# A change to a kernel

A Trainium2 kernel in raw Bass. Each change is traced through the code before it is run; then its result is given, and at the end why.

## The inputs

From the reference program:

~~~python
kernel_name = 'mk_hybrid_d1_jaxref_r8_65fd55'
~~~

The reference program's inputs, by name, type and shape:

~~~text
L0_attn_a_x: float32 [4, 1024, 128]
L0_attn_a_conv_w: float32 [128, 1, 4]
L0_attn_a_conv_b: float32 [128]
L0_attn_a_qk_w: float32 [256, 128]
L0_attn_a_v_w: float32 [256, 128]
L0_attn_a_g_w: float32 [256, 128]
L0_attn_a_g_b: float32 [256]
L0_attn_a_o_w: float32 [128, 256]
L0_attn_a_ln_g: float32 [128]
L0_attn_a_ln_b: float32 [128]
L0_attn_a_freqs: float32 [16, 16]
L0_attn_a_gamma: float32 [16, 1, 1]
L0_attn_b_Wq: float32 [128, 128]
L0_attn_b_Wk: float32 [128, 128]
L0_attn_b_Wv: float32 [128, 128]
L0_attn_b_Wo: float32 [128, 128]
L0_ffn_wqkv: float32 [2, 128, 1536]
L0_ffn_q_scale: float32 [2, 64]
L0_ffn_k_scale: float32 [2, 64]
L0_ffn_wo: float32 [2, 512, 128]
L0_ffn_ln_g: float32 [2, 128]
L0_ffn_ln_b: float32 [2, 128]
L0_ffn_w1: float32 [2, 128, 682]
L0_ffn_b1: float32 [2, 682]
L0_ffn_w2: float32 [2, 341, 128]
L0_ffn_b2: float32 [2, 128]
~~~

## The kernel

This version passes the check below. Parts that the changes do not touch are left out, as marked.

~~~python
import math
from contextlib import ExitStack
import concourse.bass as bass
from concourse import mybir
P = 128
NB, T = 4, 1024
NT = T // P
PAD = 4
EPS = 1e-5
F32 = mybir.dt.float32
BF16 = mybir.dt.bfloat16
ALU = mybir.AluOpType
ACT = mybir.ActivationFunctionType
AX_X = mybir.AxisListType.X
DEPTH = 2
NH, DH = 8, 64
INNER = NH * DH
NPAIR = NH // 2
WIN = 64
# ... lines 20 to 23 left out
QUAD = 4
NQ = NH // QUAD
NSTEP = NB * NQ
LAG = 3
PR = 4
CT = 2
TABLES = 1 + 10 * CT + 2
BH, BD = 16, 8
BG = 4
# ... lines 33 to 38 stand in the diff
    def at(self, g, k):
        return g * self.per + (self.credit + k)
def allocators(nc, ctx, prefix):
    def sb(name, shape, dt=F32):
        return ctx.enter_context(nc.sbuf_tensor(prefix + name, shape, dt))
    def ps(name, shape, dt=F32):
        return ctx.enter_context(nc.psum_tensor(prefix + name, shape, dt))
    def sem(name):
        return nc.alloc_semaphore(prefix + name)
    return sb, ps, sem
class Norm:
    def __init__(self, sem, keep, chunks, banks, dst, rs, sq):
        self.keep, self.chunks, self.banks = keep, chunks, banks
        self.dst, self.rs, self.sq = dst, rs, sq
# ... lines 53 to 75 left out
    def scalar(self, act):
        for c in range(self.chunks + 1):
            if c < self.chunks:
# ... lines 79 to 81 left out
                act.activation(self.sq[:, c % 2, :], self.dst(c), ACT.Square).then_inc(self.s_squared, 1)
            if c >= 1:
                v = c - 1
                act.wait_ge(self.s_var, v + 1)
                act.activation(self.rs(v), self.banks[2 + v % 2][:, :], ACT.Ln,
                               bias=self.keep["eps"][:, :]).then_inc(self.s_ln, 1)
        for c in range(self.chunks):
            act.wait_ge(self.s_ln, self.chunks)
            act.activation(self.rs(c), self.rs(c), ACT.Exp, scale=-0.5).then_inc(self.s_rstd, 1)
# ... lines 91 to 98 left out
def half_columns(buffer, pad=0):
    return lambda c: buffer[:, c // 2, pad + c % 2 * 512:pad + (c % 2 + 1) * 512]
def ffn_stage(nc, d, keep, stage):
    X, ident = keep["X"], keep["ident"]
    with nc.cleanup_on_exit(), ExitStack() as ctx:
        sb, ps, sem = allocators(nc, ctx, f"ffn{stage}_")
# ... lines 105 to 107 left out
        Wo = sb("Wo", [P, NPAIR, P])
# ... lines 109 to 112 left out
        QS = sb("QS", [P, 2, DH])
        rope = sb("rope", [P, 2, NT, 2, DH])
# ... lines 115 to 117 left out
        SQ = sb("SQ", [P, 2, NH, DH])
# ... lines 119 to 122 left out
        T1 = sb("T1", [P, 2, 2, NH, DH])
# ... lines 124 to 129 left out
        NM = sb("NM", [P, PR, QUAD])
        DEN = sb("DEN", [P, PR, QUAD])
        RDEN = sb("RDEN", [P, PR, QUAD])
        PB = sb("PB", [P, PR, QUAD, P])
        PT = sb("PT", [P, 2, QUAD, P])
# ... lines 135 to 142 left out
        norm = Norm(sem, keep, NB * T // 512, [proj_ps[0], proj_ps[1], score_ps[0], score_ps[1]],
                    dst=half_columns(Y[:, 0], PAD), rs=half_columns(U, PAD),
                    sq=T1[:, 0, :, :, :].rearrange("p c h k -> p c (h k)"))
        s_const, s_attn_w, s_mlp_w, s_zero, s_pads, s_scaled, s_added = (
            sem(n) for n in ("const", "attn_w", "mlp_w", "zero", "pads", "scaled", "added"))
        s_half = sem("half")
        count = lambda name, per, credit=0: Count(sem(name), per, credit)
# ... lines 150 to 158 left out
        scores, negmax, probs = count("scores", NSTEP, NSTEP), count("negmax", NSTEP), count("probs", NSTEP, 2)
        rden, normed = count("rden", NSTEP), count("normed", NSTEP)
# ... lines 161 to 169 left out
        PROJ_USE = [("q", 2), ("k", 2), ("v", 2), ("qt", 1), ("kt", 1)]
# ... lines 171 to 175 left out
        def wait_proj_bank(pe, kind, b, g):
            step, place = divmod(proj_use(kind, b) - 2, len(PROJ_USE))
            was, ahead = PROJ_USE[place]
# ... lines 179 to 190 left out
        def groups(eng, enter, attention, quad, mlp, mlp_at=MLP_AT):
# ... lines 192 to 236 left out
        def cols(t, late=0):
# ... lines 238 to 240 left out
        def _(sp):
# ... lines 242 to 257 left out
        def _(pe):
# ... lines 259 to 268 left out
            def attention(name, n, g, t, l):
                if name in ("proj_qk", "proj_v"):
# ... lines 271 to 274 left out
                    for c, kind in ((0, "q"), (1, "k")) if name == "proj_qk" else ((2, "v"),):
                        wait_proj_bank(pe, kind, b, g)
                        done = v_proj if kind == "v" else qk_proj
# ... lines 278 to 616 left out
def attn_a_stage(nc, d, keep):
    X, ident = keep["X"], keep["ident"]
    with nc.cleanup_on_exit(), ExitStack() as ctx:
        sb, ps, sem = allocators(nc, ctx, "attn_a_")
        XIN = sb("XIN", [P, NB * NT, P])
        XN = sb("XN", [P, NB, PAD + T])
        Wq, Wv, Wg = sb("Wq", [P, CT, P]), sb("Wv", [P, CT, P]), sb("Wg", [P, CT, P])
        Wo = sb("Wo", [P, CT, P])
# ... lines 625 to 635 left out
        ones = sb("ones", [P, T])
        shift = sb("shift", [P, 1])
        XC = sb("XC", [P, T])
        SQ = sb("SQ", [P, T])
# ... lines 640 to 646 left out
        RS = sb("RS", [P, NB, T])
        bank = [ps(f"bank{i}", [P, 512]) for i in range(8)]
# ... lines 649 to 655 left out
        s_x, s_w, s_xt, s_xe, s_zero, s_tab, s_gp, s_trig, s_sin, s_gamma, s_angle = (
            sem(n) for n in ("x", "w", "xt", "xe", "zero", "tab", "gp", "trig", "sin", "gamma", "angle"))
        count = lambda name, per, credit=0: Count(sem(name), per, credit)
# ... lines 659 to 661 left out
        q_ready, kcos, decayed, av, avg, summed, scaled, out_ready = (
            count(n, 1, 1) for n in ("q_ready", "kcos", "decayed", "av", "avg", "summed", "scaled", "out_ready"))
        conv = count("conv", 4)
        o_mm, o_read = count("o_mm", 1, 1), count("o_read", 1, 1)
        s_gained, s_added = sem("gained"), sem("added")
# ... lines 667 to 669 left out
        def _(sp):
# ... lines 671 to 676 left out
        def _(pool):
# ... lines 678 to 697 left out
        def _(pe):
# ... lines 699 to 740 left out
        def _(act):
# ... lines 742 to 751 left out
            def halves(dst, banks, func, **more):
# ... lines 753 to 772 left out
        def _(dve):
# ... lines 774 to 803 left out
            for c in range(CT):
                ang_c = cos[:, c, :]
                def done(ins):
                    nonlocal k
                    k += 1
                    ins.then_inc(s_trig, 1)
                    dve.wait_ge(s_trig, k)
# ... lines 811 to 828 left out
            with dve.Fori(0, NB) as b:
# ... lines 830 to 843 left out
                for c in range(CT):
# ... lines 845 to 848 left out
                    dve.tensor_tensor(Q[:, PAD:PAD + T], RAW[:, :], RN[:, :], ALU.mult).then_inc(q_ready.sem, 1)
# ... lines 850 to 863 left out
                    dve.tensor_tensor(A[:, :], A[:, :], G[:, :], ALU.mult).then_inc(avg.sem, 1)
# ... lines 865 to 868 left out
                    dve.tensor_tensor(M[:, :], M[:, :], rdecay[:, c, :], ALU.mult).then_inc(scaled.sem, 1)
                    dve.wait_ge(scaled.sem, scaled.at(n, 1))
# ... lines 871 to 873 left out
                    dve.tensor_tensor(OUT[:, c, :], M[:, :], Q[:, PAD:PAD + T], ALU.mult).then_inc(out_ready.sem, 1)
# ... lines 875 to 878 left out
                last.then_inc(o_read.sem, 1)
            end.vector(dve)
            for c in range(end.chunks):
                dve.wait_ge(end.s_out, c + 1)
                x = X[:, c * 512:(c + 1) * 512]
                dve.scalar_tensor_tensor(out=x, in0=end.dst(c), scalar=lg[:, 0:1], in1=x,
                                         op0=ALU.mult, op1=ALU.add).then_inc(s_gained, 1)
                dve.wait_ge(s_gained, c + 1)
                dve.tensor_scalar(x, x, lb[:, :], None, ALU.add).then_inc(s_added, 1)
            dve.wait_ge(s_added, end.chunks)
def wait(eng, sem, value):
    if not isinstance(value, int) or value > 0:
        eng.wait_ge(sem, value)
def attn_b_stage(nc, d, keep):
    X = keep["X"]
    with nc.cleanup_on_exit(), ExitStack() as ctx:
        sb, ps, sem = allocators(nc, ctx, "attn_b_")
        XN = sb("XN", [P, NB, T])
        XB = sb("XB", [P, T])
        W = sb("W", [P, 4, P])
        Wv, Wo = sb("Wv", [P, P]), sb("Wo", [P, P])
        rope = sb("rope", [P, 4, T])
        causal = sb("causal", [P, 2, P], BF16)
# ... lines 902 to 960 stand in the diff
                work(b)
        def chunk_keys(i, c):
            return c * 512, min((c + 1) * 512, (i + 1) * P)
        block = ctx.enter_context(nc.Block())
        @block.sync
        def _(sp):
            for i, n in enumerate(("WqT", "WqpT", "WkT", "WkpT")):
                sp.dma_start(W[:, i, :], d[n]).then_inc(s_w, 16)
            sp.dma_start(Wv[:, :], d["WvT"]).then_inc(s_w, 16)
# ... lines 970 to 977 stand in the diff
                    sp.dma_start(qk_dram[w][:, bass.ds(b * P, P), :].rearrange("a c t -> c a t"), RP[:, w, :, :])\
                      .then_inc(s_parts_out[w], 16)
# ... lines 980 to 1032 stand in the diff
                for w in range(4):
                    wait(pe, turned.sem, turned.at(b, w - 1))
                    for h in range(2):
                        last = pe.matmul(s2_ps[w % 2][:, h * 512:(h + 1) * 512], W[:, w, :],
                                         XB[:, h * 512:(h + 1) * 512], start=True, stop=True)
                    last.then_inc(ab_mm.sem, 1)
                wait(pe, v_copied.sem, v_copied.at(b, 0))
                for t in range(NT):
                    last = pe.matmul(s1_ps[t // 4][:, t % 4 * P:(t % 4 + 1) * P], XB[:, t * P:(t + 1) * P], Wv[:, :],
                                     start=True, stop=True)
                last.then_inc(v_mm.sem, 1)
# ... lines 1044 to 1125 stand in the diff
            def split(b):
                for w in range(2):
                    act.wait_ge(rsum.sem, rsum.at(b, w + 1))
                    wait(act, s_parts_out[w], 16 * b)
                    act.activation(RP[:, w, 0, :], R[:, :], ACT.Copy).then_inc(p1.sem, 1)
# ... lines 1131 to 1164 stand in the diff
                        wait(dve, p3.sem, p3.at(b, 0))
                    for i, dst in enumerate((T1, T2)):
                        dve.wait_ge(ab_mm.sem, ab_mm.at(b, 2 * w + i + 1))
                        wait(dve, rsum.sem, rsum.at(b, w))
                        for h in range(2):
                            half = slice(h * 512, (h + 1) * 512)
                            last = dve.tensor_tensor(dst[:, half], s2_ps[i][:, half], rope[:, 2 * w + i, half], ALU.mult)
                        last.then_inc(turned.sem, 1)
                    dve.wait_ge(turned.sem, turned.at(b, 2 * w + 2))
                    wait(dve, p3.sem, p3.at(b, w))
                    dve.tensor_tensor(R[:, :], T1[:, :], T2[:, :], ALU.add).then_inc(rsum.sem, 1)
                    dve.wait_ge(p1.sem, p1.at(b, w + 1))
                    dve.wait_ge(rsum.sem, rsum.at(b, w + 1))
                    dve.tensor_tensor(R[:, :], R[:, :], RP[:, w, 0, :], ALU.subtract).then_inc(r1.sem, 1)
                    dve.wait_ge(p2.sem, p2.at(b, w + 1))
                    dve.wait_ge(r1.sem, r1.at(b, w + 1))
                    dve.tensor_tensor(RP[:, w, 2, :], R[:, :], RP[:, w, 1, :], ALU.subtract).then_inc(p3.sem, 1)
                dve.wait_ge(v_mm.sem, v_mm.at(b, 1))
                for g in range(BH // BG):
# ... lines 1184 to 1264 stand in the diff
        sb, ps, sem = allocators(nc, ctx, "out_")
        O = sb("O", [P, NB * NT, P])
        bank = [ps(f"bank{i}", [P, 512]) for i in range(4)]
        s_turned, s_copied, s_stored = sem("turned"), sem("copied"), sem("stored")
# ... lines 1269 to 1271 left out
        def _(pe):
            for n in range(N):
                if n >= 4:
                    pe.wait_ge(s_copied, n - 3)
                for i in range(4):
                    at = (4 * n + i) * P
                    last = pe.transpose(bank[n % 4][:, i * P:(i + 1) * P], X[:, at:at + P], ident[:, :])
                last.then_inc(s_turned, 1)
        @block.vector
        def _(dve):
            for n in range(N):
                dve.wait_ge(s_turned, n + 1)
                dve.tensor_copy(O[:, 4 * n:4 * n + 4, :].rearrange("p t c -> p (t c)"), bank[n % 4][:, :])\
                   .then_inc(s_copied, 1)
        @block.sync
        def _(sp):
            for n in range(N):
                sp.wait_ge(s_copied, n + 1)
                b, t = n // 2, n % 2 * 4
                sp.dma_start(out[b, t * P:(t + 4) * P, :].rearrange("(t p) c -> p t c", p=P),
                             O[:, 4 * n:4 * n + 4, :]).then_inc(s_stored, 16)
            sp.wait_ge(s_stored, 16 * N)
def network(nc, d, out):
    part = lambda name: {k[len(name) + 1:]: v for k, v in d.items() if k.startswith(name + "_")}
    shared = part("shared")
    with ExitStack() as ctx:
        sb = lambda name, shape, dt=F32: ctx.enter_context(nc.sbuf_tensor(name, shape, dt))
        keep = {"X": sb("X", [P, NB * T]), "ident": sb("ident", [P, P]), "identb": sb("identb", [P, P], BF16),
# ... lines 1300 to 1314 left out
def xpos_tables(np):
    half = np.arange(0, DH, 2, dtype=np.float32)
# ... lines 1317 to 1320 left out
    scale = base[None, :] ** ((t - T // 2) / (WIN // 2)).astype(np.float64)[:, None]
# ... lines 1322 to 1335 left out
def kernel(**inputs):
# ... lines 1337 to 1345 left out
    arrays = {
        "shared_ident": np.eye(P, dtype=np.float32),
        "shared_identb": np.eye(P, dtype=np.float32).astype(bf16),
        "shared_mean": np.full((P, P), 1.0 / P, np.float32),
        "shared_centre": (np.eye(P) - 1.0 / P).astype(np.float32),
        "shared_eps": np.full((P, 1), EPS, np.float32),
        "attn_a_x": a["attn_a_x"],
        "attn_a_pos": np.arange(T, dtype=np.float32).reshape(1, T),
        "attn_a_shift": np.full((P, 1), 10 * math.log(2), np.float32),
        "attn_a_heads16": np.kron(np.eye(P // 16), np.ones((16, 16))).astype(np.float32),
# ... lines 1356 to 1363 left out
        "attn_a_g_b": tiles(a["attn_a_g_b"]),
        "attn_a_ln_g": column(a["attn_a_ln_g"]),
        "attn_a_ln_b": column(a["attn_a_ln_b"]),
        "ffn_band": band_masks(np).astype(bf16),
# ... lines 1368 to 1373 stand in the diff
        "attn_b_WkpT": a["attn_b_Wk"][pairs].T,
        "attn_b_WvT": a["attn_b_Wv"].T,
        "attn_b_WoT": a["attn_b_Wo"].T,
    }
    chunked = lambda v: np.concatenate([v, np.zeros(v.shape[:-1] + (NHC * HC - HID_DIM,), v.dtype)], -1)\
# ... lines 1379 to 1390 left out
    for name, value in arrays.items():
        feeds[f"in_{name}_dram"] = np.ascontiguousarray(value)
        d[name] = nc.dram_tensor(f"in_{name}_dram", value.shape, mybir.dt.from_np(value.dtype),
                                 kind="ExternalInput").ap()
# ... lines 1395 to 1397 left out
~~~

## The check

Each version is built for the chip and then run in the instruction-level simulator with its race detector on. The run must end, and the outputs must be finite and agree with the reference within bounds. A version can fail by a data race, a semaphore race, a deadlock, NaN or inf, wrong values, a read of memory that it has not written, or a refusal by the build. The simulator fills memory that was never written with NaN and refuses most reads of bytes that still belong to an earlier tile.

## Change 1, to the kernel above

~~~diff
--- before.py
+++ after.py
@@ -33,6 +33,9 @@
 NG = NB * BH // BG
 PARTS = 3
 KS9 = PARTS * PARTS * BD
+VCOLS = 32
+RING = 3
+TURN_SLOT = 5
 class Count:
     def __init__(self, sem, per, credit=0):
         self.sem, self.per, self.credit = sem, per, credit
@@ -902,59 +905,77 @@
         T1, T2 = sb("T1", [P, T]), sb("T2", [P, T])
         R = sb("R", [P, T])
         RP = sb("RP", [P, 2, PARTS, T], BF16)
-        VB = sb("VB", [P, NG, NT, BG, BD + 1])
-        VQ = sb("VQ", [P, BG, NT, BD + 1])
-        QS = sb("QS", [KS9 + PARTS, BG, T], BF16)
-        KS = sb("KS", [KS9 + PARTS, BG, T], BF16)
-        ones = sb("ones", [PARTS, BG, T], BF16)
-        NX = sb("NX", [P, 2, 2, NT])
-        NM = sb("NM", [P, 2, NT])
-        NP = sb("NP", [P, 2, PARTS, NT], BF16)
-        NR = sb("NR", [P, 2, NT])
-        zeros = sb("zeros", [P, NT])
-        MT = sb("MT", [PARTS * NT, 2, P], BF16)
-        PT = sb("PT", [P, 4, T])
-        OS = sb("OS", [BD + 1, 2, T])
-        OA = sb("OA", [P, 2, T])
-        DA = sb("DA", [P, 2, T])
-        DEN = sb("DEN", [P, NB * BH * T // P])
+        VB = sb("VB", [P, NG, NT, BG, BD])
+        VQ = sb("VQ", [P, 2, BG, NT, VCOLS])
+        QS = sb("QS", [KS9 + PARTS, RING, BG, T], BF16)
+        KS = sb("KS", [KS9 + PARTS, RING, BG, T], BF16)
+        NX = sb("NX", [P, 2, 2, BG, NT])
+        NM = sb("NM", [P, 2, BG * NT])
+        NP = sb("NP", [P, 2, PARTS, BG * NT], BF16)
+        NR = sb("NR", [P, 2, BG * NT])
+        zeros = sb("zeros", [P, BG * NT])
+        MT = sb("MT", [PARTS * BG * NT, 2, P], BF16)
+        PT = sb("PT", [P, 2, BG, T])
+        OS = sb("OS", [P, 2, T])
+        OA, DA = rope[:, 0:2, :], rope[:, 2:4, :]
         s1_ps = [ps(f"s1_{i}", [P, 512]) for i in range(2)]
         o_ps = [ps(f"o_{i}", [P, 512]) for i in range(2)]
         s2_ps = [ps(f"s2_{i}", [P, 1024]) for i in range(2)]
         qk_dram = nc.dram_tensor("attn_b_qk_parts", (2, PARTS, NB * P, T), BF16, kind="Internal").ap()
-        o_dram = nc.dram_tensor("attn_b_o", (NB * BH, BD + 1, T), F32, kind="Internal").ap()
-        rden_dram = nc.dram_tensor("attn_b_rden", (P, NB * BH * T // P), F32, kind="Internal").ap()
         norm = Norm(sem, keep, NB * T // 512, [o_ps[0], o_ps[1], s1_ps[0], s1_ps[1]], dst=half_columns(XN),
-                    rs=half_columns(PT), sq=T1[:, :].rearrange("p (a t) -> p a t", a=2))
-        s_w, s_set, s_zeros = sem("w"), sem("set"), sem("zeros")
+                    rs=half_columns(PT[:, 0]), sq=T1[:, :].rearrange("p (a t) -> p a t", a=2))
+        s_w, s_set, vq_set = sem("w"), sem("set"), sem("vq_set")
         count = lambda name, per: Count(sem(name), per)
         xb, ab_mm, v_mm = count("xb", 1), count("ab_mm", 4), count("v_mm", 1)
         turned, rsum, p1, r1, p2, p3 = (count("rotated", 4), count("rsum", 2), count("p1", 2), count("r1", 2),
                                         count("p2", 2), count("p3", 2))
         s_parts_out = [sem("q_out"), sem("k_out")]
         v_copied = count("v_copied", 1)
-        UNITS = 13
-        TURN = 3
-        s_load = [sem(f"load{h}") for h in range(BG)]
-        s_rows = [sem(f"rows{h}") for h in range(BG)]
-        s_stored = [sem(f"stored{i}") for i in range(2)]
-        s1_mm, s1_read = count("s1_mm", UNITS * BG), count("s1_read", UNITS * BG)
-        parts = count("parts", 4 * BG)
-        maxima = count("maxima", BG)
-        s2_mm, probs, pv = count("s2_mm", NT * BG), count("probs", NT * BG), count("pv", NT * BG)
-        vq, o_read = count("vq", BG), count("o_read", 2 * BG)
-        s_back = [sem("back0"), sem("back1")]
-        s_den = sem("den")
-        s_rden, s_scaled, s_out_mm, s_added = sem("rden"), sem("scaled"), sem("out_mm"), sem("added")
-        CHUNKS = [(i, c) for i in reversed(range(NT)) for c in range(i // 4 + 1)]
-        SLOTS = [1, 1, 1, 1, 1, 1, 2, 2, 2, 1]
-        assert len(CHUNKS) == UNITS - 1 and sum(SLOTS) == UNITS
-        def over_groups(eng, step, last=NG):
-            for h in range(BG):
-                step(0, h, True, h >= 1, h >= 2)
-            with eng.Fori(1, last) as n:
-                for h in range(BG):
-                    step(n, h, True, True, True)
+        s_load = [sem(f"load{i}") for i in range(RING)]
+        s_rows = [sem(f"rows{i}") for i in range(2)]
+        s_back = [[sem(f"back{half}_{i}") for i in range(2)] for half in range(2)]
+        s1_mm, s1_read, maxima, parts = sem("s1_mm"), sem("s1_read"), sem("maxima"), sem("parts")
+        s2_mm, probs, pv, vq = sem("s2_mm"), sem("probs"), sem("pv"), sem("vq")
+        o_read = [sem("o_read0"), sem("o_read1")]
+        s_rden, s_scaled, s_added = sem("rden"), sem("scaled"), sem("added")
+        SETS, LOADS, WLOADS = 3, 6 * BG, 8 + RING
+        def max_heads(i, c):
+            pack = BG if (i, c) in ((0, 0), (4, 1)) else 2 if (i, c) in ((1, 0), (5, 1)) else 1
+            return [(g, pack) for g in range(0, BG, pack)]
+        def max_group(n, slot):
+            m = n + 1 if slot <= TURN_SLOT - 1 else n + 2
+            return m if 0 <= m < NG else None
+        def max_units(slot):
+            i = NT - 1 - slot
+            return [(i, c, g, pack) for c in range(i // 4 + 1) for g, pack in max_heads(i, c)]
+        def exp_heads(j):
+            pack = 1 if j < 4 else 2 if j < 6 else BG
+            return [(g, pack) for g in range(0, BG, pack)]
+        def final_step(b):
+            return min(4 * b + 5, NG)
+        s1_at, s2_at, pv_at = {}, {}, {}
+        for n in range(-2, NG + 1):
+            for slot in range(NT):
+                m = max_group(n, slot)
+                if m is not None:
+                    for i, c, g, pack in max_units(slot):
+                        s1_at[m, i, c, g] = len(s1_at)
+                if slot == TURN_SLOT and 0 <= n + 1 < NG:
+                    s1_at["turn", n + 1] = len(s1_at)
+                if 0 <= n < NG:
+                    for g, pack in exp_heads(slot):
+                        s2_at[n, slot, g] = len(s2_at)
+                    for half in range(slot // 4, 2):
+                        pv_at[n, slot, half] = len(pv_at)
+            for b in range(NB):
+                if n == final_step(b):
+                    for half in range(2):
+                        s1_at["out", b, half] = len(s1_at)
+        def last_max(m):
+            i, c, g, pack = max_units(TURN_SLOT - 1)[-1]
+            return s1_at[m, i, c, g]
+        def last_exp(n, j):
+            return s2_at[n, j, exp_heads(j)[-1][0]]
         def over_sequences(eng, work):
             work(0)
             with eng.Fori(1, NB) as b:
@@ -970,8 +991,9 @@
             sp.dma_start(rope[:, :, :], d["rope"]).then_inc(s_w, 16)
             sp.dma_start(causal[:, :, :], d["causal"]).then_inc(s_w, 16)
             sp.dma_start(Wo[:, :], d["WoT"]).then_inc(s_w, 16)
-            sp.wait_ge(s_set, 1)
-            sp.dma_start(KS[KS9:KS9 + PARTS, :, :], ones[:, :, :]).then_inc(s_w, 16)
+            for k in range(RING):
+                sp.dma_start(KS[KS9:KS9 + PARTS, k, :, :], d["ones"].unsqueeze(1).broadcast_to([PARTS, BG, T]))\
+                  .then_inc(s_w, 16)
             def store_parts(b):
                 for w in range(2):
                     sp.wait_ge(p3.sem, p3.at(b, w + 1))
@@ -980,53 +1002,50 @@
             over_sequences(sp, store_parts)
             for w in range(2):
                 sp.wait_ge(s_parts_out[w], 16 * NB)
-            def load(n, h):
-                rows = bass.ds(n * (BG * BD) + h * BD, BD)
-                for a in range(PARTS):
-                    at = slice(a * PARTS * BD, (a + 1) * PARTS * BD)
-                    q = qk_dram[0][a, rows, :].unsqueeze(0).broadcast_to([PARTS, BD, T])
-                    k = qk_dram[1][:, rows, :]
-                    sp.dma_start(QS[at, h, :], q).then_inc(s_load[h], 16)
-                    sp.dma_start(KS[at, h, :], k).then_inc(s_load[h], 16)
-            for h in range(BG):
-                load(0, h)
-            def step(n, h, s1, turn, s2, ahead=True):
-                k = (h - 1) % BG
-                if turn:
-                    sp.wait_ge(s1_read.sem, s1_read.at(n, UNITS * h + TURN + 1))
-                    sp.dma_start(QS[KS9:KS9 + PARTS, k, :], MT[:, k % 2, :]).then_inc(s_rows[k], 16)
-                if s2:
-                    k = (h - 2) % BG
-                    if ahead:
-                        sp.wait_ge(s2_mm.sem, s2_mm.at(n, NT * (h - 1)))
-                        load(n + (h - 2 - k) // BG + 1, k)
-                    sp.wait_ge(o_read.sem, o_read.at(n, 2 * (h - 1)))
-                    sp.dma_start(o_dram[bass.ds(n * BG + h - 2, 1), :, :].rearrange("a e t -> (a e) t"),
-                                 OS[:, h % 2, :]).then_inc(s_stored[h % 2], 16)
-            over_groups(sp, step, NG - 1)
-            for h in range(BG):
-                step(NG - 1, h, True, True, True, ahead=h < 2)
-            step(NG, 0, False, True, True, ahead=False)
-            step(NG, 1, False, False, True, ahead=False)
-            for i in range(2):
-                sp.wait_ge(s_stored[i], 16 * NG * BG // 2)
-            spread = lambda a: a.rearrange("a e (k t) -> a (e k) t", k=2)
-            sp.dma_start(DEN[:, :], spread(o_dram[:, BD:BD + 1, :])).then_inc(s_den, 16)
-            for b in range(2):
-                sp.dma_start(OA[:, b, :], o_dram[b * BH:(b + 1) * BH, 0:BD, :]).then_inc(s_back[b], 16)
-            sp.wait_ge(s_rden, 1)
-            sp.dma_start(rden_dram, DEN[:, :]).then_inc(s_den, 16)
-            sp.wait_ge(s_den, 32)
-            for b in range(NB):
+            def load(m):
+                for g in range(BG):
+                    rows = slice((m * BG + g) * BD, (m * BG + g + 1) * BD)
+                    for a in range(PARTS):
+                        at = slice(a * PARTS * BD, (a + 1) * PARTS * BD)
+                        q = qk_dram[0][a, rows, :].unsqueeze(0).broadcast_to([PARTS, BD, T])
+                        k = qk_dram[1][:, rows, :]
+                        sp.dma_start(QS[at, m % RING, g, :], q).then_inc(s_load[m % RING], 16)
+                        sp.dma_start(KS[at, m % RING, g, :], k).then_inc(s_load[m % RING], 16)
+            def store_out(n, half):
+                b = n // 4
+                sp.wait_ge(o_read[half], n + 1)
                 if b >= 2:
-                    sp.wait_ge(s_out_mm, b - 1)
-                    sp.dma_start(OA[:, b % 2, :], o_dram[b * BH:(b + 1) * BH, 0:BD, :]).then_inc(s_back[b % 2], 16)
-                rows = rden_dram[2 * b * BH:2 * (b + 1) * BH, :].rearrange("(a k) t -> a (k t)", k=2)
-                sp.dma_start(DA[:, b % 2, :], rows.unsqueeze(1).broadcast_to([BH, BD, T])).then_inc(s_back[b % 2], 16)
+                    sp.wait_ge(s1_mm, s1_at["out", b - 2, half] + 1)
+                else:
+                    sp.wait_ge(turned.sem, 4 * NB)
+                cols = slice(half * 512, (half + 1) * 512)
+                for g in range(BG):
+                    to = slice(n % 4 * 32 + g * BD, n % 4 * 32 + (g + 1) * BD)
+                    sp.dma_start(OA[to, b % 2, cols], OS[32 * g:32 * g + BD, n % 2, cols])\
+                      .then_inc(s_back[half][n % 2], 16)
+                    sp.dma_start(DA[to, b % 2, cols], OS[32 * g + BD:32 * g + 2 * BD, n % 2, cols])\
+                      .then_inc(s_back[half][n % 2], 16)
+            def rows(m):
+                sp.wait_ge(s1_read, s1_at["turn", m] + 1)
+                sp.dma_start(QS[KS9:KS9 + PARTS, m % RING, :, :].rearrange("a g t -> a (g t)"), MT[:, m % 2, :])\
+                  .then_inc(s_rows[m % 2], 16)
+            for m in range(RING):
+                load(m)
+            rows(0)
+            for n in range(NG):
+                if n >= 1:
+                    store_out(n - 1, 1)
+                store_out(n, 0)
+                if n + 1 < NG:
+                    rows(n + 1)
+                if n + RING < NG:
+                    sp.wait_ge(s2_mm, last_exp(n, NT - 1) + 1)
+                    load(n + RING)
+            store_out(NG - 1, 1)
         @block.tensor
         def _(pe):
             norm.tensor(pe, lambda c: X[:, c * 512:(c + 1) * 512])
-            pe.wait_ge(s_w, 16 * 9)
+            pe.wait_ge(s_w, 16 * WLOADS)
             pe.wait_ge(norm.s_out, norm.chunks)
             def project(b):
                 pe.wait_ge(xb.sem, xb.at(b, 1))
@@ -1044,82 +1063,97 @@
             over_sequences(pe, project)
             pe.wait_ge(v_copied.sem, NB)
             pe.wait_ge(turned.sem, 4 * NB)
-            def max_unit(n, h, u):
-                i, c = CHUNKS[u if u < TURN else u - 1]
+            def max_unit(m, i, c, g, pack):
+                k = s1_at[m, i, c, g]
                 lo, hi = chunk_keys(i, c)
-                bank = s1_ps[(UNITS * h + u) % 2]
-                wait(pe, s1_read.sem, s1_read.at(n, UNITS * h + u - 1))
+                width = hi - lo
+                bank = s1_ps[k % 2]
+                wait(pe, s1_read, k - 1)
                 diagonal = hi == (i + 1) * P
                 if diagonal:
-                    pe.matmul(bank[:, hi - lo - P:hi - lo], keep["identb"][:, :], causal[:, 0, :], start=True,
+                    at = bank[:, 0:pack * width].rearrange("p (q w) -> p q w", q=pack)[:, :, width - P:width]
+                    pe.matmul(at, keep["identb"][:, :], causal[:, 0:1, :].broadcast_to([P, pack, P]), start=True,
                               stop=True)
-                pe.matmul(bank[:, 0:hi - lo], QS[0:KS9, h, i * P:(i + 1) * P], KS[0:KS9, h, lo:hi],
-                          start=not diagonal, stop=True, skip_group_check=True).then_inc(s1_mm.sem, 1)
-            def turn_unit(n, h):
-                bank = s1_ps[(UNITS * h + TURN) % 2]
-                k = (h - 1) % BG
-                wait(pe, s1_read.sem, s1_read.at(n, UNITS * h + TURN - 1))
-                pe.wait_ge(parts.sem, parts.at(n, 4 * h))
-                pe.matmul(bank[0:PARTS * NT, 0:P], NP[:, k % 2, :, :].rearrange("p a i -> p (a i)"),
-                          keep["identb"][:, :], start=True, stop=True).then_inc(s1_mm.sem, 1)
-            def exp_unit(n, h, j):
-                k = (h - 2) % BG
+                for q in range(pack):
+                    last = pe.matmul(bank[:, q * width:(q + 1) * width], QS[0:KS9, m % RING, g + q, i * P:(i + 1) * P],
+                                     KS[0:KS9, m % RING, g + q, lo:hi], start=not diagonal, stop=True,
+                                     skip_group_check=True)
+                last.then_inc(s1_mm, 1)
+            def turn_unit(m):
+                k = s1_at["turn", m]
+                pe.wait_ge(s1_read, k - 1)
+                pe.wait_ge(parts, 4 * (m + 1))
+                pe.matmul(s1_ps[k % 2][0:PARTS * BG * NT, 0:P], NP[:, m % 2, :, :].rearrange("p a i -> p (a i)"),
+                          keep["identb"][:, :], start=True, stop=True).then_inc(s1_mm, 1)
+            def exp_unit(n, j, g, pack):
+                k = s2_at[n, j, g]
                 width = T - j * P
-                bank = s2_ps[j % 2]
-                wait(pe, probs.sem, probs.at(n, NT * (h - 2) + j - 1))
+                pitch = T // pack if j < 7 else P
+                bank = s2_ps[k % 2]
+                wait(pe, probs, k - 1)
+                if (j, g) == (0, 0):
+                    pe.wait_ge(s_rows[n % 2], 16 * (n // 2 + 1))
+                each = max(1, 512 // pitch)
+                for q in range(0, pack, each):
+                    at = bank[:, q * pitch:q * pitch + each * min(pitch, 512)]\
+                        .rearrange("p (q w) -> p q w", q=each)[:, :, 0:P]
+                    pe.matmul(at, keep["identb"][:, :], causal[:, 1:2, :].broadcast_to([P, each, P]), start=True,
+                              stop=True)
+                for q in range(pack):
+                    for lo in range(0, width, 512):
+                        hi = min(width, lo + 512)
+                        last = pe.matmul(bank[:, q * pitch + lo:q * pitch + hi],
+                                         KS[:, n % RING, g + q, j * P:(j + 1) * P],
+                                         QS[:, n % RING, g + q, j * P + lo:j * P + hi], start=lo > 0, stop=True,
+                                         skip_group_check=True)
+                last.then_inc(s2_mm, 1)
+            def value_block(n, j, half):
                 if j == 0:
-                    pe.wait_ge(s_rows[k], 16 * (n + 1 + (h - 2 - k) // BG))
-                pe.matmul(bank[:, 0:P], keep["identb"][:, :], causal[:, 1, :], start=True, stop=True)
-                for lo in range(0, width, 512):
-                    hi = min(width, lo + 512)
-                    last = pe.matmul(bank[:, lo:hi], KS[:, k, j * P:(j + 1) * P], QS[:, k, j * P + lo:j * P + hi],
-                                     start=lo > 0, stop=True, skip_group_check=True)
-                last.then_inc(s2_mm.sem, 1)
-            def value_unit(n, h, j):
-                k = (h - 2) % BG
-                if j == 0:
-                    wait(pe, o_read.sem, o_read.at(n, 2 * (h - 2)))
-                    pe.wait_ge(vq.sem, vq.at(n, h - 1))
-                pe.wait_ge(probs.sem, probs.at(n, NT * (h - 2) + j + 1))
-                for half in range(j // 4, 2):
-                    lo, hi = max(j * P, half * 512), (half + 1) * 512
-                    last = pe.matmul(o_ps[half][0:BD + 1, lo - half * 512:512], VQ[:, k, j, :],
-                                     PT[:, j % 4, lo - j * P:hi - j * P], start=(j == 0), stop=(j % 4 == 3),
-                                     skip_group_check=True)
-                last.then_inc(pv.sem, 1)
-            def step(n, h, s1, turn, s2):
-                if s1:
-                    pe.wait_ge(s_load[h], 96 * (n + 1))
-                elif h == 0:
-                    pe.wait_ge(s1_read.sem, s1_read.at(n, 0))
-                    pe.sem_inc(s1_mm.sem, TURN)
-                u = 0
-                for slot, units in enumerate(SLOTS):
-                    if s2 and slot < NT:
-                        exp_unit(n, h, slot)
-                    for u in range(u, u + units):
-                        if u == TURN:
-                            if turn:
-                                turn_unit(n, h)
-                            elif s1:
-                                pe.wait_ge(s1_read.sem, s1_read.at(n, u))
-                                pe.sem_inc(s1_mm.sem, 1)
-                        elif s1:
-                            max_unit(n, h, u)
-                    u += 1
-                    if s2 and slot >= 2:
-                        value_unit(n, h, slot - 2)
-            over_groups(pe, step)
-            step(NG, 0, False, True, True)
-            step(NG, 1, False, False, True)
-            for b in range(NB):
-                pe.wait_ge(s_scaled, b + 1)
-                if b >= 2:
-                    pe.wait_ge(s_added, b - 1)
-                for h in range(2):
-                    last = pe.matmul(s2_ps[b % 2][:, h * 512:(h + 1) * 512], Wo[:, :],
-                                     OA[:, b % 2, h * 512:(h + 1) * 512], start=True, stop=True)
-                last.then_inc(s_out_mm, 1)
+                    wait(pe, o_read[half], n)
+                    pe.wait_ge(vq, n + 1)
+                pe.wait_ge(probs, last_exp(n, j) + 1)
+                lo, hi = max(j * P, half * 512), (half + 1) * 512
+                for g in range(BG):
+                    last = pe.matmul(o_ps[half][VCOLS * g:VCOLS * (g + 1), lo - half * 512:512], VQ[:, n % 2, g, j, :],
+                                     PT[:, j % 2, g, lo - j * P:hi - j * P], start=(j == 0),
+                                     stop=(j == 4 * half + 3), skip_group_check=True)
+                last.then_inc(pv, 1)
+            def output_unit(b, half):
+                k = s1_at["out", b, half]
+                wait(pe, s1_read, k - 1)
+                pe.wait_ge(s_scaled, 2 * b + half + 1)
+                pe.matmul(s1_ps[k % 2][:, :], Wo[:, :], OA[:, b % 2, half * 512:(half + 1) * 512],
+                          start=True, stop=True).then_inc(s1_mm, 1)
+            def step(n):
+                for slot in range(NT):
+                    m = max_group(n, slot)
+                    scores = [] if m is None else max_units(slot)
+                    if m is not None and slot == TURN_SLOT and n < 0 or (n, slot) == (-1, 0):
+                        pe.wait_ge(s_load[m % RING], 16 * LOADS)
+                    elif m is not None and slot == TURN_SLOT:
+                        pe.wait_ge(s_load[m % RING], 16 * LOADS * (m // RING + 1))
+                    heads = exp_heads(slot) if 0 <= n < NG else []
+                    v, j = (n, slot - 1) if slot else (n - 1, NT - 1)
+                    halves = list(range(j // 4, 2)) if 0 <= v < NG else []
+                    for k, (g, pack) in enumerate(heads):
+                        exp_unit(n, slot, g, pack)
+                        for unit in scores[len(scores) * k // len(heads):len(scores) * (k + 1) // len(heads)]:
+                            max_unit(m, *unit)
+                        if k == len(heads) // 2 - 1 and len(halves) == 2:
+                            value_block(v, j, halves[0])
+                    if not heads:
+                        for unit in scores:
+                            max_unit(m, *unit)
+                    if slot == TURN_SLOT and 0 <= n + 1 < NG:
+                        turn_unit(n + 1)
+                    if halves:
+                        value_block(v, j, halves[-1])
+                for b in range(NB):
+                    if n == final_step(b):
+                        for half in range(2):
+                            output_unit(b, half)
+            for n in range(-2, NG + 1):
+                step(n)
         @block.scalar
         def _(act):
             norm.scalar(act)
@@ -1131,34 +1165,38 @@
                     act.wait_ge(r1.sem, r1.at(b, w + 1))
                     act.activation(RP[:, w, 1, :], R[:, :], ACT.Copy).then_inc(p2.sem, 1)
             over_sequences(act, split)
-            def step(n, h, s1, turn, s2):
-                if not s2:
-                    return
-                def copy_out(half):
-                    act.wait_ge(pv.sem, pv.at(n, NT * (h - 2) + 4 * half + 4))
-                    if half == 0:
-                        wait(act, s_stored[h % 2], 32 * n + 16 * (h // 2 - 1))
-                    act.activation(OS[:, h % 2, half * 512:(half + 1) * 512], o_ps[half][0:BD + 1, :], ACT.Copy)\
-                       .then_inc(o_read.sem, 1)
+            def copy_out(n, half):
+                act.wait_ge(pv, pv_at[n, 4 * half + 3, half] + 1)
+                if n >= 2:
+                    act.wait_ge(s_back[half][n % 2], 32 * BG * (n // 2))
+                act.activation(OS[:, n % 2, half * 512:(half + 1) * 512], o_ps[half][:, :], ACT.Copy)\
+                   .then_inc(o_read[half], 1)
+            def exp_unit(n, j, g, pack):
+                k = s2_at[n, j, g]
+                width = T - j * P
+                pitch = T // pack if j < 7 else P
+                act.wait_ge(s2_mm, k + 1)
+                if g == 0 and (n, j) >= (0, 2):
+                    v, i = (n, j - 2) if j >= 2 else (n - 1, j + 6)
+                    act.wait_ge(pv, pv_at[v, i, 1] + 1)
+                act.activation(PT[:, j % 2, g:g + pack, 0:width],
+                               s2_ps[k % 2][:, 0:pack * pitch].rearrange("p (q w) -> p q w", q=pack)[:, :, 0:width],
+                               ACT.Exp).then_inc(probs, 1)
+            for n in range(NG):
                 for j in range(NT):
-                    width = T - j * P
-                    act.wait_ge(s2_mm.sem, s2_mm.at(n, NT * (h - 2) + j + 1))
-                    wait(act, pv.sem, pv.at(n, NT * (h - 2) + j - 3))
-                    act.activation(PT[:, j % 4, 0:width], s2_ps[j % 2][:, 0:width], ACT.Exp).then_inc(probs.sem, 1)
-                    if j == 6:
-                        copy_out(0)
-                copy_out(1)
-            over_groups(act, step)
-            step(NG, 0, False, True, True)
-            step(NG, 1, False, False, True)
+                    for g, pack in exp_heads(j):
+                        exp_unit(n, j, g, pack)
+                        if (j, g) == (1, 0) and n >= 1:
+                            copy_out(n - 1, 1)
+                        if (j, g) == (5, 0):
+                            copy_out(n, 0)
+            copy_out(NG - 1, 1)
         @block.vector
         def _(dve):
-            dve.memset(ones[:, :, :], 1.0).then_inc(s_set, 1)
-            dve.memset(NX[:, :, 1, 0:4], 3e38).then_inc(s_set, 1)
+            dve.memset(NX[:, :, 1, :, 0:4], 3e38).then_inc(s_set, 1)
             norm.vector(dve)
-            dve.wait_ge(s_w, 16 * 9)
-            dve.wait_ge(s_set, 2)
-            dve.wait_ge(s_zeros, 2)
+            dve.wait_ge(s_w, 16 * WLOADS)
+            dve.wait_ge(s_set, SETS)
             def rotate(b):
                 for w in range(2):
                     if w == 0:
@@ -1184,81 +1222,112 @@
                     for half in range(2):
                         v = s1_ps[half][:, :].rearrange("p (t g h e) -> p t g h e", t=4, g=BH // BG, h=BG)[:, :, g]
                         last = dve.tensor_copy(
-                            VB[:, bass.ds(b * (BH // BG) + g, 1), 4 * half:4 * half + 4, :, 0:BD]
+                            VB[:, bass.ds(b * (BH // BG) + g, 1), 4 * half:4 * half + 4, :, :]
                             .rearrange("p a t h e -> p (a t) h e"), v)
                 last.then_inc(v_copied.sem, 1)
             over_sequences(dve, rotate)
             dve.wait_ge(v_copied.sem, NB)
-            def step(n, h, s1, turn, s2):
-                if s1:
-                    wait(dve, pv.sem, pv.at(n, NT * (h - 3)))
-                    dve.tensor_copy(VQ[:, h, :, :], VB[:, bass.ds(n, 1), :, h, :].rearrange("p a t e -> p (a t) e"))\
-                       .then_inc(vq.sem, 1)
-                    wait(dve, parts.sem, parts.at(n, 4 * (h - 1)))
-                elif h == 0:
-                    dve.wait_ge(s1_mm.sem, s1_mm.at(n, TURN))
-                    dve.sem_inc(s1_read.sem, TURN)
-                for u in range(UNITS):
-                    bank = s1_ps[(UNITS * h + u) % 2]
-                    if u == TURN:
-                        if turn:
-                            k = (h - 1) % BG
-                            dve.wait_ge(s1_mm.sem, s1_mm.at(n, UNITS * h + u + 1))
-                            o = (h - 3) % BG
-                            wait(dve, s_rows[o], 16 * (n + 1 + (h - 3 - o) // BG))
-                            dve.tensor_copy(MT[:, k % 2, :], bank[0:PARTS * NT, 0:P]).then_inc(s1_read.sem, 1)
-                        elif s1:
-                            dve.wait_ge(s1_mm.sem, s1_mm.at(n, u + 1))
-                            dve.sem_inc(s1_read.sem, 1)
-                    elif s1:
-                        i, c = CHUNKS[u if u < TURN else u - 1]
-                        lo, hi = chunk_keys(i, c)
-                        dve.wait_ge(s1_mm.sem, s1_mm.at(n, UNITS * h + u + 1))
-                        dve.tensor_reduce(NX[:, h % 2, c, i:i + 1], bank[:, 0:hi - lo], AX_X, ALU.max, negate=True)\
-                           .then_inc(s1_read.sem, 1)
-                if s1:
-                    dve.wait_ge(s1_read.sem, s1_read.at(n, UNITS * (h + 1)))
-                    dve.tensor_tensor(NM[:, h % 2, :], NX[:, h % 2, 0, :], NX[:, h % 2, 1, :], ALU.min)\
-                       .then_inc(maxima.sem, 1)
-            over_groups(dve, step)
-            step(NG, 0, False, True, True)
-            dve.wait_ge(s_den, 16)
-            dve.reciprocal(DEN[:, :], DEN[:, :]).then_inc(s_rden, 1)
-            for b in range(NB):
-                dve.wait_ge(s_back[b % 2], 32 * (b // 2 + 1))
-                dve.tensor_tensor(OA[:, b % 2, :], OA[:, b % 2, :], DA[:, b % 2, :], ALU.mult).then_inc(s_scaled, 1)
-                dve.wait_ge(s_out_mm, b + 1)
-                x = X[:, b * T:(b + 1) * T]
-                for h in range(2):
-                    x = X[:, b * T + h * 512:b * T + (h + 1) * 512]
-                    last = dve.tensor_tensor(x, s2_ps[b % 2][:, h * 512:(h + 1) * 512], x, ALU.add)
-                last.then_inc(s_added, 1)
-            dve.wait_ge(s_added, NB)
+            def max_unit(m, i, c, g, pack):
+                k = s1_at[m, i, c, g]
+                lo, hi = chunk_keys(i, c)
+                dve.wait_ge(s1_mm, k + 1)
+                dve.tensor_reduce(NX[:, m % 2, c, g:g + pack, i],
+                                  s1_ps[k % 2][:, 0:pack * (hi - lo)].rearrange("p (q w) -> p q w", q=pack),
+                                  AX_X, ALU.max, negate=True).then_inc(s1_read, 1)
+            def maximum(m):
+                i = m % 2
+                dve.wait_ge(s1_read, last_max(m) + 1)
+                if m >= 2:
+                    dve.wait_ge(parts, 4 * (m - 1))
+                nx = lambda c: NX[:, i, c, :, :].rearrange("p g t -> p (g t)")
+                dve.tensor_tensor(NM[:, i, :], nx(0), nx(1), ALU.min).then_inc(maxima, 1)
+            def turn_unit(m):
+                k = s1_at["turn", m]
+                dve.wait_ge(s1_mm, k + 1)
+                if m >= 2:
+                    dve.wait_ge(s_rows[m % 2], 16 * (m // 2))
+                dve.tensor_copy(MT[:, m % 2, :], s1_ps[k % 2][0:PARTS * BG * NT, 0:P]).then_inc(s1_read, 1)
+            def denominators(b, lo, hi):
+                half = lo // 512
+                for i in range(2):
+                    dve.wait_ge(s_back[half][i], 32 * BG * (2 * b + 2))
+                dve.reciprocal(DA[:, b % 2, lo:hi], DA[:, b % 2, lo:hi]).then_inc(s_rden, 1)
+            def scale(b, half):
+                cols = slice(half * 512, (half + 1) * 512)
+                dve.wait_ge(s_rden, 4 * b + 2 * half + 2)
+                dve.tensor_tensor(OA[:, b % 2, cols], OA[:, b % 2, cols], DA[:, b % 2, cols], ALU.mult)\
+                   .then_inc(s_scaled, 1)
+            def output_unit(b, half):
+                k = s1_at["out", b, half]
+                dve.wait_ge(s1_mm, k + 1)
+                x = X[:, b * T + half * 512:b * T + (half + 1) * 512]
+                dve.tensor_tensor(x, s1_ps[k % 2][:, :], x, ALU.add).then_inc(s1_read, 1)
+            for n in range(-2, NG + 1):
+                closing = [b for b in range(NB - 1) if n == final_step(b)]
+                for slot in range(NT):
+                    m = max_group(n, slot)
+                    if m is not None:
+                        for unit in max_units(slot):
+                            max_unit(m, *unit)
+                        if slot == TURN_SLOT - 1:
+                            maximum(m)
+                    if slot == TURN_SLOT and 0 <= n + 1 < NG:
+                        turn_unit(n + 1)
+                    for b in closing:
+                        if 1 <= slot <= 4:
+                            denominators(b, 256 * (slot - 1), 256 * slot)
+                        if slot in (5, 6):
+                            scale(b, slot - 5)
+                    if n == NG - 1 and slot == 6:
+                        denominators(NB - 1, 0, 256)
+                        denominators(NB - 1, 256, 512)
+                        scale(NB - 1, 0)
+                if n == NG:
+                    denominators(NB - 1, 512, 768)
+                    denominators(NB - 1, 768, 1024)
+                    scale(NB - 1, 1)
+                for b in range(NB):
+                    if n == final_step(b):
+                        for half in range(2):
+                            output_unit(b, half)
+            dve.wait_ge(s1_read, len(s1_at))
         @block.gpsimd
         def _(pool):
-            pool.memset(VB[:, :, :, :, :], 1.0).then_inc(s_zeros, 1)
-            pool.memset(zeros[:, :], 0.0).then_inc(s_zeros, 1)
+            pool.memset(zeros[:, :], 0.0).then_inc(s_set, 1)
+            pool.memset(VQ[:, :, :, :, :], 0.0).then_inc(vq_set, 1)
+            pool.wait_ge(vq_set, 1)
+            pool.memset(VQ[:, :, :, :, BD:2 * BD], 1.0).then_inc(s_set, 1)
             pool.wait_ge(norm.s_out, norm.chunks)
             def fetch(b):
                 wait(pool, v_mm.sem, v_mm.at(b, 0))
                 pool.tensor_copy(XB[:, :], XN[:, bass.ds(b, 1), :].rearrange("p a t -> p (a t)")).then_inc(xb.sem, 1)
             over_sequences(pool, fetch)
-            pool.wait_ge(s_zeros, 2)
-            def step(n, h, s1, turn, s2):
-                i = h % 2
-                pool.wait_ge(maxima.sem, maxima.at(n, h + 1))
-                wait(pool, s1_mm.sem, s1_mm.at(n, UNITS * (h - 1) + TURN + 1))
+            pool.wait_ge(s_set, SETS)
+            pool.wait_ge(v_copied.sem, NB)
+            def values(m):
+                if m >= 2:
+                    pool.wait_ge(pv, pv_at[m - 2, NT - 1, 1] + 1)
+                pool.tensor_copy(VQ[:, m % 2, :, :, 0:BD].rearrange("p h t e -> p t h e"), VB[:, m, :, :, :])\
+                    .then_inc(vq, 1)
+            def offsets(m):
+                i = m % 2
+                pool.wait_ge(maxima, m + 1)
+                if m >= 2:
+                    pool.wait_ge(s1_mm, s1_at["turn", m - 2] + 1)
                 nm, nr = NM[:, i, :], NR[:, i, :]
                 part = lambda a: NP[:, i, a, :]
-                done = lambda k: pool.wait_ge(parts.sem, parts.at(n, 4 * h + k))
-                pool.tensor_tensor(part(0), nm, zeros[:, :], ALU.add).then_inc(parts.sem, 1)
-                done(1)
-                pool.tensor_tensor(nr, nm, part(0), ALU.subtract).then_inc(parts.sem, 1)
-                done(2)
-                pool.tensor_tensor(part(1), nr, zeros[:, :], ALU.add).then_inc(parts.sem, 1)
-                done(3)
-                pool.tensor_tensor(part(2), nr, part(1), ALU.subtract).then_inc(parts.sem, 1)
-            over_groups(pool, step)
+                pool.tensor_tensor(part(0), nm, zeros[:, :], ALU.add).then_inc(parts, 1)
+                pool.wait_ge(parts, 4 * m + 1)
+                pool.tensor_tensor(nr, nm, part(0), ALU.subtract).then_inc(parts, 1)
+                pool.wait_ge(parts, 4 * m + 2)
+                pool.tensor_tensor(part(1), nr, zeros[:, :], ALU.add).then_inc(parts, 1)
+                pool.wait_ge(parts, 4 * m + 3)
+                pool.tensor_tensor(part(2), nr, part(1), ALU.subtract).then_inc(parts, 1)
+            values(0)
+            for m in range(NG):
+                offsets(m)
+                if m + 1 < NG:
+                    values(m + 1)
 def output_stage(nc, out, keep):
     X, ident = keep["X"], keep["ident"]
     with nc.cleanup_on_exit(), ExitStack() as ctx:
@@ -1368,6 +1437,7 @@
         "ffn_rope": xpos_tables(np),
         "attn_b_causal": causal_masks(np).astype(bf16),
         "attn_b_rope": rope_tables(np),
+        "attn_b_ones": np.ones((PARTS, T), np.float32).astype(bf16),
         "attn_b_WqT": a["attn_b_Wq"].T,
         "attn_b_WqpT": a["attn_b_Wq"][pairs].T,
         "attn_b_WkT": a["attn_b_Wk"].T,
~~~

### Trace

1. The hunks in order.
 - Constants `VCOLS`, `RING`, `TURN_SLOT` are added.
 - Buffers: QS/KS become rings of 3 groups, PT becomes 2 × 4 heads, VQ is padded to 32 columns, OA/DA alias `rope`. The scratch DRAM tensors for o and rden go.
 - The semaphores become plain counters, with the schedule dictionaries `s1_at`, `s2_at`, `pv_at`.
 - SP: ones come from DRAM; `load` is rewritten for a whole group, `rows` and `store_out` are new.
 - PE, ACT, DVE and Pool loops are unrolled over groups.
 - Input `attn_b_ones` is added.

2. Space. The replaced buffers go from about 85 KiB per partition to about 114: QS and KS 24 each, PT 32, VB 16, VQ 8, OS 8, small ones about 2. With XN 16, rope 16, X 16, RP 12, T1/T2 8, XB and R 8 and weights about 4, the printed total is about 195 KiB plus a few small keep tensors. The Trainium skill's SBUF page gives about 208 usable. PSUM is 2+2+4 = 8 banks.

3. Setup counts. `s_w` gets 4+1+3 loads plus RING = 11 = `WLOADS`. `s_set` gets NX, zeros and the VQ ones = 3 = `SETS`. The VQ zero fill is ordered before the ones by `pool.wait_ge(vq_set, 1)`. NX c=1, i 0..3 holds 3e38, and `max_units` writes c=1 only for i ≥ 4. The name `attn_b_ones` loses its prefix in `part`, giving `d["ones"]`.

4. Do PE and DVE follow `s1_at`? Group 0 takes slots 5–7 at n=-2 and slots 0–4 at n=-1; the turn of 0 is at n=-1, slot 5, after group 1's i=2 units. PE emits `scores` in slices `len*k//len(heads)`, which cover the list in order, then the turn, then the outputs at step end. DVE does the same order. At n=16 `max_group` is None and only the out units of b=3 remain. Bank k%2 is protected by `wait(pe, s1_read, k - 1)`. The counts agree.

5. Packed max units. (0,0) and (4,1): width 128 × 4 = 512; (1,0) and (5,1): 256 × 2 = 512. All four are diagonal chunks. The mask matmul with start=True clears the bank's bits and sets only the last 128 columns per head; scores with start=False add there and overwrite the rest, by the skill's PSUM page. The reduce gives [P, pack] into `NX[..., g:g + pack, i]`.

6. Packed exp units. j<4: pitch 1024, one mask, second half start=lo>0. j=4,5: pitch 512, each=1, one mask per bank. j=6: pitch 256, each=2, masks at 0 and 512. j=7: pitch 128, each=4, one bank. Every matmul stays inside a bank, and ACT reads only `0:width` of each pitch, so no unwritten column is read.

7. Value blocks. Output `o_ps[half][32g:32g+32]`, lhsT [128, 32], four groups open in one bank. Does one head's start clear another's sums? The zero region is bank × quadrant, and each head owns one quadrant, so no. At j=0 each half receives all 512 columns, and stop is at j=3 or 7. Column tile starts 0/32/64/96 are named legal. Columns 16..31 of VQ are zero, so all 128 rows copied by ACT are written.

8. QS/KS ring. Load makes 4·3·2 = 24 = `LOADS` DMAs. Group 3 (n=1, slot 5) waits s_load[0] ≥ 768. It is issued after `last_exp(0, 7) + 1`; PE matmuls finish in order, so group 0's readers are done, and PE had already taken the full 384, so partial counts cannot mix. `rows(m)` writes partitions 72..74 while max units read 0:72; the older exp of m-3 was awaited by SP before `load(m)`. PE waits `s_rows[n % 2]` ≥ 16(n//2+1) before j=0.

9. Rows layout. NP is (a, g, t), giving 96 PSUM rows × 128; flattened it is a, g, t·128+p, matching `a (g t)` of QS. MT reuse waits `s_rows` ≥ 16(m//2): m=2 needs 16, row 0. NM reuse: m=2 waits parts ≥ 4. NP reuse: Pool waits turn m-2. NX reuse falls after `maximum(m)` and after DVE's turn unit of m, whose `s1_mm` wait follows `maximum(m)` through `maxima` and `parts`.

10. PT, depth two. ACT at (n,2,0) waits pv of (n,0,1); PE ran that block at slot 1's end. At (n,0) it waits (n-1,6), run in slot 7. `pv_at` lists half 0 then 1, which PE keeps: halves[0] goes out mid-slot at k=1 (or k=0 with two heads), halves[-1] at the end. j=7 is emitted at the next step's slot 0, j=7 of group 15 at n=16.

11. Possible cycle: value_block(n,0,1) needs o_read[1] ≥ n, from copy_out(n-1,1), which ACT runs after exp (n,1,0). That exp is issued at slot 1's start and needs pv (n-1,7), finished in slot 0. Only forward edges. Pool `values(m+1)` needs pv (m-1,7), in step m slot 0, before the turn of m+1 at slot 5. No cycle there.

12. OS and OA/DA. Each store makes 8 DMAs = 128 on `s_back[half][n % 2]`; copy_out(2) waits 128, and store n+2 follows that copy, so two stores never share a count in flight. denominators(0) waits 256 on both parities, groups 0..3. For b=3 half 0 it waits 1024 at n=15, slot 6: store_out(15,0) needs pv (15,3,0), PE slot 4, and PE needs nothing from DVE there. Half 1 is at n=16, after PE's (15,7). The alias over rope is held by `sp.wait_ge(turned.sem, 4 * NB)`; for b ≥ 2 by the out unit of b-2, which follows the scale through `s_scaled`.

13. Output. s_rden counts 4 per b; scale(3,0) needs 14, after two reciprocals. `s_scaled` is 2b+half+1. DVE's last wait is `len(s1_at)`, covering all X adds. Partition placement n%4·32+g·8 matches the head order of `qk_dram` and Wo.

14. Operands. GpSimd touches only SBUF. The VQ ones memset has dims 2,4,8,8 whose outer three are evenly strided; it fits four step/count pairs. Memory and engine rules hold for what is printed.

15. No fault was found. The riskiest new access is the four-quadrant accumulation in one bank with starts at j=0, closed by `o_ps[half][VCOLS * g:VCOLS * (g + 1), ...]`, one quadrant per head; next is the rope alias, closed by the `turned` wait. A builder limit on the start at partition 96 is the residual doubt. The forecast is a pass.

Verdict before the run: it passes the check (chance of passing: 83 in 100).

### Result

The version passed the check. It also gave the right result on a Trainium2 chip.

## Why change 1 passed

A near version failed with a semaphore race:

~~~text
SemaphoreRace: Activation (I-10824) waits for semaphore $127 attn_b_back0_0 >= 128, which can be met by SP (I-5403) (incremented it to 16), SP (I-5404) (incremented it to 32), SP (I-5405) (incremented it to 48), SP (I-5406) (incremented it to 64), SP (I-5407) (incremented it to 80), SP (I-5408) (incremented it to 96), SP (I-5409) (incremented it to 112), SP (I-5410) (incremented it to 128) and also by SP (I-5450) (incremented it to 144), SP (I-5451) (incremented it to 160), SP (I-5452) (incremented it to 176), SP (I-5453) (incremented it to 192), SP (I-5454) (incremented it to 208), SP (I-5455) (incremented it to 224), SP (I-5456) (incremented it to 240), SP (I-5457) (incremented it to 256): [cut]
~~~

From that version to this one:

~~~diff
--- before.py
+++ after.py
@@ -1023,7 +1023,7 @@
                     to = slice(n % 4 * 32 + g * BD, n % 4 * 32 + (g + 1) * BD)
                     sp.dma_start(OA[to, b % 2, cols], OS[32 * g:32 * g + BD, n % 2, cols])\
-                      .then_inc(s_back[half][b % 2], 16)
+                      .then_inc(s_back[half][n % 2], 16)
                     sp.dma_start(DA[to, b % 2, cols], OS[32 * g + BD:32 * g + 2 * BD, n % 2, cols])\
-                      .then_inc(s_back[half][b % 2], 16)
+                      .then_inc(s_back[half][n % 2], 16)
             def rows(m):
                 sp.wait_ge(s1_read, s1_at["turn", m] + 1)
@@ -1169,6 +1169,5 @@
                 act.wait_ge(pv, pv_at[n, 4 * half + 3, half] + 1)
                 if n >= 2:
-                    b = (n - 2) // 4
-                    act.wait_ge(s_back[half][b % 2], 32 * BG * (4 * (b // 2) + (n - 2) % 4 + 1))
+                    act.wait_ge(s_back[half][n % 2], 32 * BG * (n // 2))
                 act.activation(OS[:, n % 2, half * 512:(half + 1) * 512], o_ps[half][:, :], ACT.Copy)\
                    .then_inc(o_read[half], 1)
@@ -1251,5 +1250,6 @@
             def denominators(b, lo, hi):
                 half = lo // 512
-                dve.wait_ge(s_back[half][b % 2], 2 * 16 * BG * 4 * (b // 2 + 1))
+                for i in range(2):
+                    dve.wait_ge(s_back[half][i], 32 * BG * (2 * b + 2))
                 dve.reciprocal(DA[:, b % 2, lo:hi], DA[:, b % 2, lo:hi]).then_inc(s_rden, 1)
             def scale(b, half):
~~~

The easiest place to break was the reuse of OS. `copy_out(2, half)` overwrites the slot that group 0's eight DMAs read, and it must know that exactly those eight have finished.

In the near version the stores counted on `s_back[half][b % 2]`. Groups 0 to 3 all have b = 0, so groups 0 and 1 both incremented `back0_0`. Group 1's `store_out` waits for `o_read` and `turned`, not for group 0's DMAs to finish. The Activation wait for 128 could therefore be met by I-5403 to I-5410 (likely group 0) or with help from I-5450 to I-5457 (likely group 1). The message states the race. The Trainium skill's DMA page gives the hardware reason: when two DMAs in flight share a semaphore, a later one's increments can fill an earlier one's count.

Here the index is `n % 2`. Group 1 counts on its own semaphore, and group 2's store waits for `o_read` ≥ 3, which follows `copy_out(2)` and its wait for 128. At most one store per semaphore is in flight. `denominators` waits on both parities for `32 * BG * (2 * b + 2)`: 256 for b = 0, 1024 for b = 3, the exact totals through group 4b + 3.

The trace in hindsight. The forecast was right. Step 12 decided it: eight DMAs make 128, and store n+2 follows the copy that waited for them, so "two stores never share a count in flight". That is the point on which the near version failed. Step 15 ranked the four-quadrant accumulation as the riskiest access instead, though step 12 had already closed the semaphore one. The result settles the doubt about output starting at partition 96, and the total in step 2, which left the small keep tensors uncounted. The match of head order with Wo in step 13 is borne out by the correct values.

To carry over. When double-buffered stores signal by counted DMA semaphores, check that each store's first increment follows either the wait for the previous store on that semaphore or that store's own increments. Here indexing the semaphore by the buffer slot gives this.
